# A change to a kernel

A Trainium2 kernel in raw Bass. Each change is traced through the code before it is run; then its result is given, and at the end why.

## The inputs

From the reference program:

~~~python
kernel_name = 'mk_adj_resnorm_d4_adj_r2_64a9f6'
~~~

The reference program's inputs, by name, type and shape:

~~~text
x: float32 [64, 128, 128]
adj: int32 [64, 128, 128]
nodemask: float32 [64, 128]
L0_gnn_W_fwd: float32 [128, 128]
L0_gnn_W_bwd: float32 [128, 128]
L0_gnn_W_loop: float32 [128, 128]
L0_gnn_Wg_fwd: float32 [128, 128]
L0_gnn_Wg_bwd: float32 [128, 128]
L0_gnn_Wg_loop: float32 [128, 128]
L0_gnn_b_fwd: float32 [39, 128]
L0_gnn_b_bwd: float32 [39, 128]
L0_gnn_b_loop: float32 [1, 128]
L0_gnn_bg_fwd: float32 [39, 128]
L0_gnn_bg_bwd: float32 [39, 128]
L0_gnn_bg_loop: float32 [1, 128]
L1_gnn_W: float32 [128, 128]
L1_gnn_a_1: float32 [128, 1]
L1_gnn_a_2: float32 [128, 1]
L1_gnn_a_12: float32 [128, 128]
L1_gnn_W_1: float32 [128, 128]
L1_gnn_W_2: float32 [128, 128]
L2_gnn_Wq: float32 [128, 128]
L2_gnn_bq: float32 [128]
L2_gnn_Wk: float32 [128, 128]
L2_gnn_bk: float32 [128]
L2_gnn_Wv: float32 [128, 128]
L2_gnn_bv: float32 [128]
L2_gnn_Wo: float32 [128, 128]
L2_gnn_bo: float32 [128]
L3_gnn_W: float32 [128, 128]
L3_gnn_a: float32 [32]
~~~

## The kernel

This version passes the check below. Parts that the changes do not touch are left out, as marked.

~~~python
from contextlib import ExitStack
import concourse.bass as bass
from concourse import mybir
F32 = mybir.dt.float32
BF16 = mybir.dt.bfloat16
I32 = mybir.dt.int32
ALU = mybir.AluOpType
ACT = mybir.ActivationFunctionType
AX = mybir.AxisListType
GRAPHS, N, D = 64, 128, 128
LAYERS = 4
G = 4
BATCHES = GRAPHS // G
W = G * D
HEADS = 8
HD = D // HEADS
HP = 32
HQ = 4
ALPHA = 0.2
EPS = 1e-5
MASKED = -1e30
LOWEST = -3e38
REL_LAST = 40
RELS = REL_LAST - 1
def need(eng, sem, value):
    if not isinstance(value, int) or value > 0:
        eng.wait_ge(sem, value)
def need_or(eng, sem, value, before, count):
    if isinstance(value, int) and value <= 0:
        eng.wait_ge(before, count)
    else:
        eng.wait_ge(sem, value)
SELECTOR_STEPS = (5, 7, 8, 9, 11, 12, 13, 17)
POOL_SET = 17
LEFT, ENTERED = (2, 4), 5
AHEAD, BEHIND = 4, 14
LAP, EARLY = 6, 2
def graph(t):
    return 0 <= t < GRAPHS
def real(b):
    return not isinstance(b, int) or 0 <= b < BATCHES
def every_batch(eng, body, before=False, after=0):
    for b in range(-1 if before else 0, BATCHES + after):
        body(b, b % 2, b // 2)
def later_layers(layer1, enter, layer2, layer3):
    for t in range(BATCHES + 1):
        layer1(t)
    enter()
    for t in range(1, ENTERED):
        layer2(t)
        if t in LEFT:
            layer1(BATCHES + 2 + LEFT.index(t))
    two_layers(layer2, layer3)
def two_layers(layer2, layer3):
    for t in range(ENTERED, GRAPHS):
        layer2(t)
    for t in range(GRAPHS + BEHIND):
        layer2(GRAPHS + t)
        layer3(t)
def build(nc, t, out):
    ctx = ExitStack()
    with ctx:
        def sb(name, shape, dt=F32):
            return ctx.enter_context(nc.sbuf_tensor(name, shape, dt))
        sems = {}
        def sem(name):
            if name not in sems:
                sems[name] = ctx.enter_context(nc.semaphore(name))
            return sems[name]
        def loaded(what, b):
            return (sem(f"{what}_loaded{b}"), 16) if b < BATCHES // 2 else (sem(f"loaded{b}"), 32)
        quad = ctx.enter_context(nc.psum_tensor("quad", [128, 2048], F32))
        pair = [quad[:, i * 1024:i * 1024 + 1024] for i in range(2)]
        pair += [ctx.enter_context(nc.psum_tensor(f"pair{i}", [128, 1024], F32))[:] for i in range(2, 4)]
        bank = [pair[i // 2][:, i % 2 * 512:i % 2 * 512 + 512] for i in range(8)]
        def cols(i, n=D):
            return slice(i * n, i * n + n)
# ... lines 78 to 84 left out
        NAT = ["L0_gnn_W_loop", "L0_gnn_Wg_loop", "L1_gnn_W", "L1_gnn_a_12", "L2_gnn_Wq", "L2_gnn_Wk",
# ... lines 86 to 110 left out
        bil = sb("bil", [128, 128])
        wa1 = sb("wa1", [128, 128])
        gT = {k: sb(f"gT_{k}", [128, 128]) for k in ("loop", "fwd", "bwd")}
        qT_w = sb("qT_w", [128, 128])
        kT_w = sb("kT_w", [128, 128])
        vT_w = sb("vT_w", [128, 128])
        oT_w = sb("oT_w", [128, 128])
        a3_prod = sb("a3_prod", [128, 2 * D])
        a3_sum = sb("a3_sum", [128, 2 * HEADS])
        wh_w = sb("wh_w", [128, D + 2 * HEADS])
        X = sb("X", [128, GRAPHS * D])
        mask1 = sb("mask1", [128, GRAPHS * N], BF16)
        mask2 = sb("mask2", [128, GRAPHS * N], BF16)
        top = sb("top", [128, BATCHES])
        topmost = sb("topmost", [128, 1])
        toprow = sb("toprow", [1, 1])
        flag = sb("flag", [1, 1], I32)
        gx = sb("gx", [128, D])[:]
        xg = sb("xg", [128, D])
        xT = [sb(f"xT{s}", [128, W]) for s in range(2)]
        yb = [sb(f"yb{s}", [128, W]) for s in range(4)]
        bn = [sb(f"bn{s}", [128, G * 6]) for s in range(2)]
        mv = [sb(f"mv{s}", [128, G * 3]) for s in range(2)]
        ln = [sb(f"ln{s}", [128, 2 * G]) for s in range(2)]
        loopm = [sb(f"loopm{s}", [128, W]) for s in range(2)]
        hg = [sb(f"hg{s}", [128, 2 * W]) for s in range(2)]
        vals = [sb(f"vals{s}", [128, W]) for s in range(2)]
        work = [sb(f"work{s}", [128, 2 * W]) for s in range(2)]
        uT = [hg[s][:, 0:W] for s in range(2)]
        y2 = [hg[s][:, W:2 * W] for s in range(2)]
        small_t = vals
        lk = [work[s][:, 0:W] for s in range(2)]
        e1 = loopm
        pT1 = [work[s][:, W:2 * W] for s in range(2)]
        elu = [sb(f"elu{s}", [128, W]) for s in range(2)]
        xw1 = [sb(f"xw1{s}", [128, W]) for s in range(2)]
        z1 = [sb(f"z1{s}", [128, W]) for s in range(2)]
        nm1 = [sb(f"nm1{s}", [128, G]) for s in range(2)]
        den1 = [sb(f"den1{s}", [128, G]) for s in range(2)]
        rd1 = [sb(f"rd1{s}", [128, G]) for s in range(2)]
        y2x = [sb(f"y2x{s}", [128, G * (D + 1)]) for s in range(2)]
        qT = [uT[s] for s in range(2)]
        arena = sb("arena", [128, 16 * W])
        adj = arena[:].bitcast(I32)
        P2 = [arena[:, cols(i, 2 * W)] for i in range(3)]
# ... lines 156 to 168 left out
        def v3(ap, a):
            return ap.rearrange("p (a c) -> p a c", a=a)
        def x_of(b):
            return X[:, bass.ts(b, W)]
        def adj_of(b):
            return adj[:, bass.ts(b, W)]
        def heads_of(mask, b, g):
            return mask[:, bass.ts(G * b + g, N)].unsqueeze(1).broadcast_to([128, HQ, N])
        def terms_of(b):
            return mask1[:, bass.ts(b % 2, (G - 1) * HEADS * N)]
        def graphs_of(b):
            return terms_of(b).rearrange("p (h g c) -> p g h c", h=HEADS, g=G - 1)
        def y_of(L, b):
            return yb[(b + 2) % 4 if L == 3 else b % 2]
        def z_of(g, n):
            return bank[6 + g // 2][:, g % 2 * (D + 1):g % 2 * (D + 1) + n]
        def first_k(b):
            return bank[1] if b < 0 else bank[7]
        def first_q(b):
            return bank[2] if b < 0 else bank[7]
        def rows_of(t):
            return RING3[t % 5]
        def attend_bank(g):
            return bank[7] if g < GRAPHS - 7 else bank[6]
        def turned(g):
            return pair[0] if g in (GRAPHS - 4, GRAPHS - 2) else pair[2]
        def pv_bank(g):
            return bank[6] if g < GRAPHS - 1 else bank[4]
        def proj(t):
            return bank[0] if t < 0 else bank[5] if t == 0 else bank[6]
        def out_bank(b):
            return bank[5] if b == BATCHES - 2 else bank[6]
        prep = []
        def add(dst, lhsT, rhs=None, after=-1):
            prep.append((dst, lhsT, rhs, after))
            return len(prep) - 1
# ... lines 205 to 227 left out
        def prep_bank(i):
            return bank[(1, 2, 6, 7)[i % 4]]
        def prep_copies(eng, copy, steps):
            for i in steps:
                dst = prep[i][0]
                eng.wait_ge(sem("prep_mm"), i + 1)
                copy(dst, prep_bank(i)[:, 0:dst.shape[-1]]).then_inc(sem("prep"), 1)
        def prep_pe(pe, steps):
            for i in steps:
                dst, lhsT, rhs, after = prep[i]
                need(pe, sem("prep"), max(after + 1, i - 3))
                o = prep_bank(i)[:, 0:dst.shape[-1]]
                if rhs is None:
                    last = nc.tensor.transpose(o, lhsT, identf[:])
                else:
                    last = nc.tensor.matmul(o, lhsT, rhs, start=True, stop=True)
                last.then_inc(sem("prep_mm"), 1)
            pe.wait_ge(sem("prep"), steps[-1] + 1)
# ... lines 246 to 251 left out
        rel = sb("rel", [128, 1])
        gmv, gbn, gln = mv[0][:, 0:2], bn[0][:, 0:6], vals[0][:, 2 * D:2 * D + 3]
        STEPS = GRAPHS * (RELS + 1)
        def read_flag(eng):
            eng.wait_ge(sem("flag_set"), 1)
            return eng.value_load(flag[0:1, 0:1], min_val=0, max_val=1)
        def if_general(eng, value, body):
            with eng.If(value > 0):
                eng.wait_ge(sem("L0_norm_done"), BATCHES)
                body(eng)
                eng.wait_ge(sem("G_again"), 16 * BATCHES)
        def general_steps(eng, step, bias=None):
            step(0, 0, True, 0)
            with eng.Fori(1, GRAPHS) as g:
                step(g, g, True, 0)
            with eng.Fori(0, RELS) as r:
                if bias:
                    bias(r)
                with eng.Fori(0, GRAPHS) as g:
                    step(GRAPHS * (r + 1) + g, g, False, r)
        def general_sync(sp, value):
            def body(sp):
                def bias(r):
                    sp.wait_ge(sem("G_hg"), GRAPHS * (r + 1))
                    for i, n in enumerate(("b_fwd", "bg_fwd", "b_bwd", "bg_bwd")):
                        src = t[f"L0_gnn_{n}"][bass.ds(r, 1), :].rearrange("a d -> (a d)").partition_broadcast(128)
                        sp.dma_start(gbias[:, cols(i)], src).then_inc(sem("G_bias"), 16)
                def load(i, g, loop, r):
                    need(sp, sem("G_sum"), i)
                    sp.dma_start(gx, t["x"][bass.ds(g, 1)].rearrange("g n d -> (g n) d")).then_inc(sem("G_x"), 16)
                    sp.dma_start(ga, t["adj"][bass.ds(g, 1)].rearrange("g n d -> (g n) d")).then_inc(sem("G_adj"), 16)
                general_steps(sp, load, bias)
                def again(g):
                    sp.wait_ge(sem("G_sum"), STEPS)
                    need(sp, sem("G_y"), g)
                    sp.dma_start(gx, t["x"][bass.ds(g, 1)].rearrange("g n d -> (g n) d")).then_inc(sem("G_x"), 16)
                    sp.wait_ge(sem("G_norm"), g + 1)
                    sp.dma_start(X[:, bass.ts(g, D)], xg[:]).then_inc(sem("G_kept"), 16)
# ... lines 290 to 296 left out
        def find_flag(dve):
            dve.wait_ge(sem("top_mm"), 1)
            nc.vector.tensor_reduce(toprow[:], bank[0][0:1, 0:128], AX.X, ALU.max).then_inc(sem("top_set"), 1)
            dve.wait_ge(sem("top_set"), 2)
            nc.vector.tensor_scalar(flag[:], toprow[:], 1.0, None, ALU.is_ge).then_inc(sem("flag_set"), 1)
# ... lines 302 to 306 left out
                def bias(r):
                    dve.wait_ge(sem("G_onehot"), GRAPHS * (r + 1))
                    dve.wait_ge(sem("G_bias"), 64 * (r + 1))
                    nc.vector.tensor_scalar(rel[:], rel[:], 1.0, None, ALU.add).then_inc(sem("G_rel"), 1)
# ... lines 311 to 353 left out
        def masks_of_heads(dve):
            dve.wait_ge(sem("params"), sems["n_params"])
            dve.wait_ge(sem("pool_ready"), 1)
            nc.vector.tensor_reduce(evenodd[:], headmask[:].rearrange("p (a b) -> p b a", b=2), AX.X, ALU.add)\
              .then_inc(sem("kmask_set"), 1)
            dve.wait_ge(sem("kmask_set"), 1)
            nc.vector.tensor_scalar(bk2[:], evenodd[:], qk_bias[:, 1:2], None, ALU.mult).then_inc(sem("kmask_set"), 1)
# ... lines 361 to 373 left out
        def general_act(act, value):
            def body(act):
                prep_copies(act, nc.scalar.copy, range(usual, len(prep)))
                def step(i, g, loop, r):
                    act.wait_ge(sem("G_hg"), i + 1)
                    gate = v3(ghg, 4)[:, 1:(2 if loop else 4):2, :]
                    nc.scalar.activation(gate, gate, ACT.Sigmoid).then_inc(sem("G_gate"), 1)
                general_steps(act, step)
            if_general(act, value, body)
# ... lines 383 to 406 left out
            def body(pool):
                def norm(g):
                    need(pool, sem("G_kept"), 16 * g)
                    pool.wait_ge(sem("G_stats"), g + 1)
                    nc.gpsimd.tensor_tensor(gln[:, 2:3], gln[:, 1:2], neghalf[:, 0:1], ALU.pow)
                    pool.drain()
                    nc.gpsimd.tensor_scalar(xg[:], yb[0][:, 0:D], gln[:, 0:1], gln[:, 2:3], ALU.add, ALU.mult)\
                      .then_inc(sem("G_norm"), 1)
                norm(0)
                with pool.Fori(1, GRAPHS) as g:
                    norm(g)
            if_general(pool, value, body)
        @block.sync
        def _(sp):
            for b in range(BATCHES):
                sp.dma_start(v3(x_of(b), G), t["x"][bass.ts(b, G)].rearrange("g n d -> n g d"))\
                  .then_inc(loaded("x", b)[0], 16)
                sp.dma_start(v3(adj_of(b), G), t["adj"][bass.ts(b, G)].rearrange("g n m -> n g m"))\
                  .then_inc(loaded("adj", b)[0], 16)
            general_sync(sp, read_flag(sp))
            sp.wait_ge(sem("pool_set"), POOL_SET)
            sp.wait_ge(sem("L1_logits_mm"), BATCHES)
            for i in range(2 * (G - 1)):
                sp.dma_start(graphs_of(i // (G - 1))[:, i % (G - 1)], v3(sel1[:], HEADS)).then_inc(sem("L3_terms"), 16)
            sp.wait_ge(sem("L3_terms"), 32 * (G - 1))
            def terms(b):
                sp.wait_ge(sem("L3_eT"), b + 1)
                need(sp, sem("L3_s_mm"), G * (b - 1))
                for part in range(3):
                    row = 32 * part + 2 * HEADS
                    sp.dma_start(terms_of(b)[row:row + 1, :].rearrange("p (h c) -> p h c", h=HEADS),
                                 eT[b % 2][32 * part:32 * part + HEADS, D:]).then_inc(sem("L3_terms"), 16)
            for b in range(4):
                terms(b)
            for b in range(BATCHES):
                if real(b + 4):
                    terms(b + 4)
                if b < BATCHES - 1:
                    sp.wait_ge(sem("L3_norm_done"), b + 1)
                    sp.dma_start(out[bass.ts(b, G)].rearrange("g n d -> n g d"), v3(x_of(b), G)).then_inc(sem("stored"), 16)
            sp.wait_ge(sem("last_norm"), 1)
            sp.dma_start(out[GRAPHS - G:GRAPHS - 1].rearrange("g n d -> n g d"), v3(x_of(BATCHES - 1)[:, 0:3 * D], G - 1))              .then_inc(sem("stored"), 16)
            sp.wait_ge(sem("last_norm"), 2)
            sp.dma_start(out[GRAPHS - 1], x_of(BATCHES - 1)[:, cols(G - 1)]).then_inc(sem("stored"), 16)
            sp.wait_ge(sem("stored"), 16 * (BATCHES + 1))
        def norm_pow(pool, L, b, s, turn):
            pool.wait_ge(sem(f"L{L}_stats_done"), b + 1)
            nc.gpsimd.tensor_tensor(ln[s][:, G:2 * G], ln[s][:, G:2 * G], neghalf[:], ALU.pow)\
              .then_inc(sem("rstd"), 1)
            pool.wait_ge(sem("rstd"), BATCHES * L + b + 1)
        def norm_scale(L, b, s, graphs):
            for g in graphs:
                last = nc.gpsimd.tensor_scalar(x_of(b)[:, cols(g)], y_of(L, b)[:, cols(g)], ln[s][:, g:g + 1],
                                               ln[s][:, G + g:G + g + 1], ALU.add, ALU.mult)
            if g == G - 1:
                last.then_inc(sem(f"L{L}_norm_done"), 1)
        def norm_pool(pool, L, b, s, turn):
            norm_pow(pool, L, b, s, turn)
            norm_scale(L, b, s, range(G))
        def y_slot_free(dve, L, b):
            if L == 3:
                if b in (2, 3):
                    dve.wait_ge(sem("L2_norm_done"), BATCHES - 3 + b)
                need(dve, sem("L3_norm_done"), b - 3)
            elif b < 2:
                if L > 0:
                    dve.wait_ge(sem(f"L{L - 1}_norm_done"), BATCHES - 1 + b)
            else:
                dve.wait_ge(sem(f"L{L}_norm_done"), b - 1)
        def stats_nodes(dve, L, b, s, graphs):
            dve.wait_ge(sem(f"L{L}_y_done"), b + 1)
            for g in graphs:
                nc.vector.bn_stats(bn[s][:, cols(g, 6)], y_of(L, b)[:, cols(g)])
        def stats_done(dve, L, s):
            dve.drain()
            for g in range(G):
                nc.vector.bn_aggr(mv[s][:, 3 * g:3 * g + 2], bn[s][:, cols(g, 6)])
            dve.drain()
            m = v3(mv[s][:], G)
            nc.vector.tensor_reduce(ln[s][:, 0:G], m[:, :, 0:1], AX.X, ALU.add, negate=True)
            nc.vector.tensor_reduce(ln[s][:, G:2 * G], m[:, :, 1:3], AX.X, ALU.add).then_inc(sem(f"L{L}_stats_done"), 1)
        def stats_dve(dve, L, b, s):
            stats_nodes(dve, L, b, s, range(G))
            stats_done(dve, L, s)
        @block.gpsimd
        def _(pool):
# ... lines 493 to 497 left out
            def select(out_, pattern, base, op=ALU.not_equal, fill=1.0, step=1):
                nonlocal steps
                nc.gpsimd.affine_select(out=out_, in_=out_, compare_op=op, fill=fill, base=base,
                                        pattern=pattern, channel_multiplier=step).then_inc(sem("pool_set"), 1)
                steps += 1
                pool.wait_ge(sem("pool_set"), steps)
# ... lines 504 to 523 left out
            def layer0(b, s, turn):
                if b == BATCHES - 1:
                    value.append(read_flag(pool))
                norm_pool(pool, 0, b, s, turn)
# ... lines 528 to 530 left out
            def layer1(t):
# ... lines 532 to 544 left out
                if real(b):
                    norm_scale(1, b, b % 2, range(G))
            def residual(b):
                pool.wait_ge(sem("L1_elu"), b + 1)
                nc.gpsimd.tensor_tensor(yb[b % 2][:], elu[b % 2][:], x_of(b), ALU.add)\
                  .then_inc(sem("L1_y_done"), 1)
            def enter():
                norm_pool(pool, 1, BATCHES - 3, (BATCHES - 3) % 2, 0)
                layer2(0)
                residual(BATCHES - 2)
            def selectors(k):
# ... lines 556 to 563 left out
                elif k % 2:
                    select(v3(sel2[:], HEADS), [[-1, HEADS], [0, 128]], -32 * (k // 2 - 1))
                else:
                    select(v3(sel1[:], HEADS), [[-1, HEADS], [0, 128]], -32 * (k // 2 - 1) - HEADS)
            def layer2(t):
                if t in SELECTOR_STEPS:
                    selectors(SELECTOR_STEPS.index(t))
                if graph(t):
                    pool.wait_ge(sem("L2_max"), t + 1)
                    nc.gpsimd.tensor_tensor(v3(P2[t % 3], HEADS), v3(P2[t % 3], HEADS),
                                            nmx2[t % 2][:].unsqueeze(2).broadcast_to([128, HEADS, N]), ALU.add)\
                      .then_inc(sem("L2_less_max"), 1)
                b, j = t // G, t % G
                if j == 2 and real(b):
                    if b == 0:
                        pool.wait_ge(sem("bo_set"), 1)
                    pool.wait_ge(sem("L2_xT_mm"), b + 1)
                    x = v3(x_of(b), G)
                    nc.gpsimd.tensor_tensor(x, x, bo2[:].unsqueeze(1).broadcast_to([128, G, D]), ALU.add)\
                      .then_inc(sem("L2_x_bo"), 1)
                b, j = t // G - 3, t % G
                if j == 3 and real(b):
                    norm_pow(pool, 2, b, b % 2, b // 2)
                    norm_scale(2, b, b % 2, (0, 1))
                if j == 0 and real(b - 1):
                    norm_scale(2, b - 1, (b - 1) % 2, (2, 3))
            def last_graphs(k, end):
                b, s = BATCHES - 1, (BATCHES - 1) % 2
                rstd = ln[s][:, G:2 * G]
                pool.wait_ge(sem("last_stats"), end)
                nc.gpsimd.tensor_tensor(rstd[:, k:end], rstd[:, k:end], neghalf[:, k:end], ALU.pow).then_inc(sem("rstd"), 1)
                pool.wait_ge(sem("rstd"), LAYERS * BATCHES - 1 + (2 if k else 1))
                for i in range(k, end):
                    last = nc.gpsimd.tensor_scalar(x_of(b)[:, cols(i)], y_of(3, b)[:, cols(i)], ln[s][:, i:i + 1],
                                                   rstd[:, i:i + 1], ALU.add, ALU.mult)
                last.then_inc(sem("last_norm"), 1)
            def layer3(t):
                if graph(t - 1):
                    pool.wait_ge(sem("L3_max"), t)
                    p = rows_of(t - 1)
                    nc.gpsimd.tensor_tensor(v3(p, HEADS), v3(p, HEADS),
                                            nmx2[(t - 1) % 2][:].unsqueeze(2).broadcast_to([128, HEADS, N]), ALU.subtract)\
                      .then_inc(sem("L3_less_max"), 1)
                b, j = t // G, t % G
                if j == 0 and real(b - 2) and b - 2 < BATCHES - 1:
                    pool.wait_ge(sem("L3_on"), G * (b - 1))
                    y = y_of(3, b - 2)
                    nc.gpsimd.tensor_tensor(y[:], y[:], x_of(b - 2), ALU.add).then_inc(sem("L3_y_done"), 1)
                if j == 3 and real(b - 2) and b - 2 < BATCHES - 1:
                    norm_pow(pool, 3, b - 2, b % 2, b // 2)
                    if t != GRAPHS - 1:
                        norm_scale(3, b - 2, b % 2, (0, 1))
                if j == 0 and real(b - 3) and b - 3 < BATCHES - 1:
                    norm_scale(3, b - 3, (b - 3) % 2, range(G) if t == GRAPHS else (2, 3))
                if t == GRAPHS + 5:
                    last_graphs(0, G - 1)
                if t == GRAPHS + 6:
                    last_graphs(G - 1, G)
            later_layers(layer1, enter, layer2, layer3)
        @block.scalar
        def _(act):
            def row(ap, n):
                return ap.rearrange("a n -> (a n)").partition_broadcast(128) if len(ap.shape) == 2 else ap.partition_broadcast(128)
            def col(ap):
                return ap.rearrange("n a -> n a") if len(ap.shape) == 2 else ap.unsqueeze(1)
            act.dma_start(nat["L0_gnn_W_loop"], t["L0_gnn_W_loop"][:, :]).then_inc(sem("L0_params"), 16)
            act.dma_start(nat["L0_gnn_Wg_loop"], t["L0_gnn_Wg_loop"][:, :]).then_inc(sem("L0_params"), 16)
            act.wait_ge(sem("pool_set"), 1)
            for part in range(3):
                at = slice(32 * part, 32 * part + 1)
                for half, n in enumerate(("b_loop", "bg_loop")):
                    act.dma_start(bias_rest[at, cols(half)], t[f"L0_gnn_{n}"][:, :]).then_inc(sem("bias_loaded"), 16)
            nc.scalar.activation(act_warm[:], minus_one[:], ACT.Sigmoid)
            loads = [(nat[n], t[n][:, :]) for n in NAT[2:]]
            loads += [(a_cols[:, 0:1], col(t["L1_gnn_a_1"])), (a_cols[:, 1:2], col(t["L1_gnn_a_2"])),
# ... lines 639 to 671 left out
            def exponential(b):
                act.wait_ge(sem("L1_less_max"), b + 1)
                need(act, sem("L1_pT_mm"), b - 1)
                nc.scalar.activation(e1[b % 2][:], lk[b % 2], ACT.Exp).then_inc(sem("L1_exp"), 1)
            def negative(b):
                act.wait_ge(sem("L1_z"), b + 1)
                need(act, sem("L1_y_done"), b - 1)
                nc.scalar.activation(elu[b % 2][:], z1[b % 2][:], ACT.Relu, bias=minus_one[:], scale=-1.0).then_inc(sem("L1_neg"), 1)
            def negative_exp(b):
                act.wait_ge(sem("L1_neg"), b + 1)
                nc.scalar.activation(elu[b % 2][:], elu[b % 2][:], ACT.Exp, scale=-1.0).then_inc(sem("L1_elu_exp"), 1)
            def transposed_out(b):
                act.wait_ge(sem("L1_pT_mm"), b + 1)
                need(act, sem("L1_z_mm"), b - 1)
                nc.scalar.copy(pT1[b % 2], bank[4]).then_inc(sem("L1_pT"), 1)
            def queries_in(b):
                act.wait_ge(sem("L2_xT_mm"), b + 1)
                if b == 0:
                    act.wait_ge(sem("L1_xw_mm"), BATCHES - 1)
                elif b == 1:
                    act.wait_ge(sem("L1_xw_mm"), BATCHES)
                else:
                    act.wait_ge(sem("L2_v_mm"), b - 1)
                nc.scalar.copy(xT[b % 2][:], proj(G * (b - 1))).then_inc(sem("L2_xT"), 1)
            def keys_out(b):
                act.wait_ge(sem("L2_k_mm"), b + 1)
                need(act, sem("L2_s_mm"), G * (b - 1))
                if b == 0:
                    act.wait_ge(sem("kmask_set"), 2)
                    act.wait_ge(sem("mask2_made"), BATCHES)
                k = kk[b % 2].rearrange("p (g e n) -> p e g n", g=G, e=2)
                for e in range(2):
                    last = nc.scalar.activation(k[:, e], v3(first_k(b - 1), G), ACT.Identity, bias=bk2[:, e:e + 1],
                                                scale=evenodd[:, e:e + 1])
                last.then_inc(sem("L2_k"), 1)
            def queries_out(b):
                act.wait_ge(sem("L2_q_mm"), b + 1)
                need(act, sem("L2_s_mm"), G * (b - 1))
                nc.scalar.activation(qT[b % 2], first_q(b - 1), ACT.Identity, bias=qk_bias[:, 2:3],
                                     scale=HD ** -0.5).then_inc(sem("L2_q"), 1)
            def enter():
                exponential(BATCHES - 1)
                keys_out(0)
                queries_out(0)
                transposed_out(BATCHES - 1)
                negative(BATCHES - 2)
                negative_exp(BATCHES - 2)
                layer2(0)
# ... lines 720 to 762 left out
            def slope(t):
                if graph(t):
                    act.wait_ge(sem("L3_s_mm"), t + 1)
                    need(act, sem("L3_max"), t - 1)
                    nc.scalar.activation(t3[t % 2], pair[t % 2], ACT.Relu, scale=ALPHA - 1.0).then_inc(sem("L3_scaled"), 1)
            def layer2(t):
# ... lines 769 to 792 left out
                if j == 3 and real(b + 1):
                    queries_out(b + 1)
                if graph(t - 3):
                    act.wait_ge(sem("L2_pv_mm"), t - 2)
                    need(act, sem("L2_out_mm"), t - 4)
                    nc.scalar.copy(oT[(t - 3) % 2][:], pv_bank(t - 3)[:, 0:2 * N]).then_inc(sem("L2_oT"), 1)
                if graph(t - 1):
                    act.wait_ge(sem("L2_less_max"), t)
                    p = P2[(t - 1) % 3]
                    nc.scalar.activation(p, p, ACT.Exp).then_inc(sem("L2_exp"), 1)
                if graph(t - 2):
                    act.wait_ge(sem("L2_pT_mm"), t - 1)
                    need(act, sem("L2_pv_mm"), t - 3)
                    nc.scalar.copy(pT2[t % 2], pair[2]).then_inc(sem("L2_pT"), 1)
            def values_out(b):
                act.wait_ge(sem("L3_v_mm"), b + 1)
                need(act, sem("L3_pv_mm"), G * (b - 1))
                nc.scalar.copy(vx[b % 2][:].rearrange("p (a c) -> p a c", c=HP)[:, :, 0:HD],
                               v3(bank[6], G * HEADS)).then_inc(sem("L3_v"), 1)
            def heads_out(g):
                act.wait_ge(sem("L3_pv_mm"), g + 1)
                need(act, sem("L3_out_mm"), g - 1)
                nc.scalar.copy(oT[g % 2][:], attend_bank(g)[:, 0:2 * N]).then_inc(sem("L3_oT"), 1)
            def exp_of(t):
                if graph(t):
                    act.wait_ge(sem("L3_less_max"), t + 1)
                    p = rows_of(t)
                    nc.scalar.activation(p, p, ACT.Exp).then_inc(sem("L3_exp"), 1)
            def layer3(t):
                g = t - 5
                if graph(g):
                    act.wait_ge(sem("L3_pT_mm"), g + 1)
                    need(act, sem("L3_pv_mm"), g - 1)
                    nc.scalar.copy(pT2[g % 2], turned(g)).then_inc(sem("L3_pT"), 1)
                if t >= GRAPHS:
                    exp_of(t - 3)
                b, k = (t + AHEAD - 1) // G, (t + AHEAD - 1) % G
                if real(b) and b > 0:
                    if k == 0 and b > 1:
                        act.wait_ge(sem("L3_xT_mm"), b + 1)
                        need(act, sem("L3_v_mm"), b - 1)
                        nc.scalar.copy(xT[b % 2][:], bank[6]).then_inc(sem("L3_xT"), 1)
                if t == 4:
                    values_out(1)
                if t >= EARLY:
                    slope(t)
                if graph(g):
                    heads_out(g)
                if t < GRAPHS:
                    exp_of(t - 3)
            later_layers(layer1, enter, layer2, layer3)
        def split_e(dve, b, o):
            e = v3(o[:, 0:G * 2 * HEADS], G)
            dve.wait_ge(sem("L3_e_mm"), b + 1)
            need(dve, sem("L3_eT_mm"), b)
            for part in range(3):
                at = v3(ep[:], G)[:, :, 32 * part:32 * part + 2 * HEADS]
                need(dve, sem("L3_split"), 5 * b + 2 * part)
                nc.vector.tensor_copy(at, e).then_inc(sem("L3_split"), 1)
                if part < 2:
                    dve.wait_ge(sem("L3_split"), 5 * b + 2 * part + 1)
                    nc.vector.tensor_tensor(e, e, at, ALU.subtract).then_inc(sem("L3_split"), 1)
        @block.vector
        def _(dve):
            for s in range(2):
                nc.vector.memset(v3(mv[s][:], G)[:, :, 2:3], EPS)
            nc.vector.memset(bias3[:], 0.0).then_inc(sem("dve_set"), 1)
            for s in range(2):
                nc.vector.memset(vx[s][:], 0.0).then_inc(sem("dve_set"), 1)
            dve.wait_ge(sem("dve_set"), 3)
            for s in range(2):
                nc.vector.memset(vx[s][:].rearrange("p (a c) -> p a c", c=HP)[:, :, HD:HD + 1], 1.0)
            dve.wait_ge(sem("dve_set"), 1)
            dve.wait_ge(sem("bias_loaded"), 96)
            for part in range(3):
                row = slice(32 * part, 32 * part + 1)
                nc.vector.tensor_copy(bias_part[:], bias_rest[:]).then_inc(sem("bias_split"), 1)
                dve.wait_ge(sem("bias_split"), 2 * part + 1)
                last = nc.vector.tensor_copy(v3(bias3[row, :], 2), bias_part[row, :].unsqueeze(1).broadcast_to([1, 2, 2 * D]))
                if part < 2:
                    last = nc.vector.tensor_tensor(bias_rest[:], bias_rest[:], bias_part[:], ALU.subtract)
                last.then_inc(sem("bias_split"), 1)
                if part < 2:
                    dve.wait_ge(sem("bias_split"), 2 * part + 2)
            def layer0(b, s, turn):
                if real(b):
# ... lines 879 to 890 left out
                if real(b - 1):
                    dve.wait_ge(sem("L0_z_mm"), b)
                    y_slot_free(dve, 0, b - 1)
                    nc.vector.scalar_tensor_tensor(yb[1 - s][:], bank[3], 0.0, x_of(b - 1), ALU.max, ALU.add)\
                      .then_inc(sem("L0_y_done"), 1)
                    if b == BATCHES - 1:
# ... lines 897 to 928 left out
            def elu_sum(b):
                s = b % 2
                dve.wait_ge(sem("L1_elu_exp"), b + 1)
                nc.vector.scalar_tensor_tensor(elu[s][:], z1[s][:], -1.0, elu[s][:], ALU.max, ALU.add)\
                  .then_inc(sem("L1_elu"), 1)
            def normalised(b):
                s = b % 2
                dve.wait_ge(sem("L1_z_mm"), b + 1)
                nc.vector.reciprocal(rd1[s][:].rearrange("p (i g) -> p i g", i=2), v3(pair[3], 2)[:, :, D:2 * D + 2:D + 1])\
                  .then_inc(sem("L1_rden"), 1)
                dve.wait_ge(sem("L1_rden"), b + 1)
                for g in range(G):
                    last = nc.vector.scalar_tensor_tensor(z1[s][:, cols(g)], z_of(g, D), rd1[s][:, g:g + 1],
                                                          xw1[s][:, cols(g)], ALU.mult, ALU.add)
                last.then_inc(sem("L1_z"), 1)
            def enter():
                stats_dve(dve, 1, BATCHES - 3, (BATCHES - 3) % 2)
                layer2(0)
                elu_sum(BATCHES - 2)
                normalised(BATCHES - 1)
            def terms_out(b):
                dve.wait_ge(sem("L3_eT_mm"), b + 1)
                need(dve, sem("L3_s_mm"), G * (b - 1))
                nc.vector.tensor_copy(eT[b % 2][:], bank[6].bitcast(BF16)[:, 0:W]).then_inc(sem("L3_eT"), 1)
            def leaky_max(t):
                if graph(t):
                    p = rows_of(t)
                    if 2 <= t <= 4:
# ... lines 957 to 966 left out
            def layer2(t):
# ... lines 968 to 972 left out
                if t == GRAPHS + 3:
                    terms_out(1)
                if graph(t):
                    p = P2[t % 3].rearrange("p (s e n) -> p s e n", s=4, e=2)
                    s = quad[:].rearrange("p (s e n) -> p s e n", s=4, e=4)[:, :, 0:2]
# ... lines 978 to 983 left out
                if j == 2 and real(b - 3):
                    stats_done(dve, 2, (b - 3) % 2)
                if graph(t):
                    dve.wait_ge(sem("L2_masked"), t + 1)
                    need(dve, sem("L2_less_max"), t - 1)
                    nc.vector.tensor_reduce(nmx2[t % 2][:], v3(P2[t % 3], HEADS), AX.X, ALU.max, negate=True)\
                      .then_inc(sem("L2_max"), 1)
                g = t - 4
                if graph(g):
                    o = bank[7][:, 0:2 * N].rearrange("p (h c) -> p h c", h=HEADS)
                    dve.wait_ge(sem("L2_out_mm"), g + 1)
                    nc.vector.reciprocal(rd3[g % 2][:], o[:, :, HD]).then_inc(sem("L2_rden"), 1)
                    if g % G == 0:
                        need(dve, sem("L2_onT_mm"), g // G - 1)
                    dve.wait_ge(sem("L2_rden"), g + 1)
                    nc.vector.tensor_tensor(v3(on[g // G % 2][:, cols(g % G)], HEADS), o[:, :, 0:HD],
                                            rd3[g % 2][:].unsqueeze(2).broadcast_to([128, HEADS, HD]), ALU.mult)\
                      .then_inc(sem("L2_on"), 1)
                if j < 2 and real(b - 3):
                    stats_nodes(dve, 2, b - 3, (b - 3) % 2, (2 * j, 2 * j + 1))
                last = b - 2 == BATCHES - 1
                if j == (0 if last else 2) and real(b - 2):
                    dve.wait_ge(sem("L2_onT_mm"), b - 1)
                    need(dve, sem("L2_o_mm"), b - 2)
                    nc.vector.tensor_copy(onT, out_bank(b - 2)).then_inc(sem("L2_onT"), 1)
                if j == (1 if last else 3) and real(b - 2):
                    dve.wait_ge(sem("L2_o_mm"), b - 1)
                    dve.wait_ge(sem("L2_x_bo"), b - 1)
                    y_slot_free(dve, 2, b - 2)
                    nc.vector.tensor_tensor(yb[b % 2][:], out_bank(b - 2), x_of(b - 2), ALU.add).then_inc(sem("L2_y_done"), 1)
            def last_graphs(k):
                b, s = BATCHES - 1, (BATCHES - 1) % 2
                y, m = y_of(3, b)[:, cols(k)], mv[s][:, 3 * k:3 * k + 3]
                if k == 0:
                    dve.wait_ge(sem("L3_norm_done"), BATCHES - 2)
                dve.wait_ge(sem("L3_on"), GRAPHS - G + k + 1)
                nc.vector.tensor_tensor(y, y, x_of(b)[:, cols(k)], ALU.add).then_inc(sem("last_y"), 1)
                dve.wait_ge(sem("last_y"), k + 1)
                nc.vector.bn_stats(bn[s][:, cols(k, 6)], y)
                dve.drain()
                nc.vector.bn_aggr(m[:, 0:2], bn[s][:, cols(k, 6)])
                dve.drain()
                nc.vector.tensor_reduce(ln[s][:, k:k + 1], m[:, 0:1], AX.X, ALU.add, negate=True)
                nc.vector.tensor_reduce(ln[s][:, G + k:G + k + 1], m[:, 1:3], AX.X, ALU.add).then_inc(sem("last_stats"), 1)
            def layer3(t):
                g = t - 6
                o = bank[7][:, 2 * N:4 * N].rearrange("p (h c) -> p h c", h=HEADS)
                if graph(g):
                    if g % G == 0:
                        y_slot_free(dve, 3, g // G)
                    dve.wait_ge(sem("L3_out_mm"), g + 1)
                    nc.vector.reciprocal(rd3[g % 2][:], o[:, :, HD]).then_inc(sem("L3_rden"), 1)
                    dve.wait_ge(sem("L3_rden"), g + 1)
                    nc.vector.tensor_tensor(v3(y_of(3, g // G)[:, cols(g % G)], HEADS), o[:, :, 0:HD],
                                            rd3[g % 2][:].unsqueeze(2).broadcast_to([128, HEADS, HD]), ALU.mult)\
                      .then_inc(sem("L3_on"), 1)
                b, k = (t + AHEAD - 1) // G, (t + AHEAD - 1) % G
                if k == 2 and real(b) and b > 1:
                    terms_out(b)
                b, j = t // G, t % G
                if t > EARLY:
                    leaky_max(t - 1)
                b, k = (t + AHEAD - 1) // G, (t + AHEAD - 1) % G
                if k == 3 and real(b) and b > 1:
                    dve.wait_ge(sem("L3_v_mm"), b + 1)
                    need(dve, sem("L3_pv_mm"), G * (b - 1))
                    nc.vector.tensor_copy(vx[b % 2][:].rearrange("p (a c) -> p a c", c=HP)[:, :, 0:HD],
                                          v3(bank[6], G * HEADS)).then_inc(sem("L3_v"), 1)
                if k == 1 and real(b) and b > 1:
                    split_e(dve, b, bank[6])
                b = t // G
                if j == 3 and real(b - 2) and b - 2 < BATCHES - 1:
                    stats_done(dve, 3, b % 2)
                if graph(g) and g >= GRAPHS - G:
                    last_graphs(g - GRAPHS + G)
                if j in (1, 2) and real(b - 2) and b - 2 < BATCHES - 1:
                    stats_nodes(dve, 3, b - 2, b % 2, (2 * j - 2, 2 * j - 1))
            later_layers(layer1, enter, layer2, layer3)
        @block.tensor
        def _(pe):
            mm = nc.tensor.matmul
            pe.wait_ge(sem("ident"), 1)
            pe.wait_ge(sem("L0_params"), 32)
            prep_pe(pe, range(first))
            def transposes(dst, src, n):
                for i in range(n):
                    last = nc.tensor.transpose(dst[:, cols(i)], src[:, cols(i)], identf[:])
                return last
            def layer0(b, s, turn):
                if real(b + 1):
                    pe.wait_ge(*loaded("x", b + 1))
                    need(pe, sem("L0_xT"), b + 1)
                    transposes(bank[0], x_of(b + 1), G).then_inc(sem("L0_xT_mm"), 1)
                if real(b):
                    pe.wait_ge(sem("L0_xT"), b + 1)
# ... lines 1079 to 1103 left out
            def layer1(t):
# ... lines 1105 to 1112 left out
                if real(t):
                    pe.wait_ge(sem("L0_norm_done"), t + 1)
                    need(pe, sem("L1_xT"), t)
                    transposes(bank[0], x_of(t), G).then_inc(sem("L1_xT_mm"), 1)
                if t == BATCHES:
                    pe.wait_ge(sem("L1_norm_done"), 1)
                    pe.wait_ge(sem("L1_xT"), BATCHES)
                    transposes(proj(-G), x_of(0), G).then_inc(sem("L2_xT_mm"), 1)
                if real(b):
                    pe.wait_ge(sem("L1_uT"), b + 1)
# ... lines 1123 to 1142 left out
            def turn_p(b):
                pe.wait_ge(sem("L1_exp"), b + 1)
                need(pe, sem("L1_pT"), b)
                transposes(bank[4], e1[b % 2], G).then_inc(sem("L1_pT_mm"), 1)
            def aggregate(b):
                pe.wait_ge(sem("L1_pT"), b + 1)
                pe.wait_ge(sem("L1_xw"), b + 1)
                need(pe, sem("L1_z"), b)
                for g in range(G):
                    last = mm(z_of(g, D + 1), pT1[b % 2][:, cols(g)], y2x[b % 2][:, cols(g, D + 1)], start=True, stop=True)
                last.then_inc(sem("L1_z_mm"), 1)
            def enter():
                turn_p(BATCHES - 1)
                pe.wait_ge(sem("L1_xw"), BATCHES)
                layer2(0)
                aggregate(BATCHES - 1)
            def scores(t):
                b, j = t // G, t % G
                if not graph(t):
                    return
                if j == 0:
# ... lines 1164 to 1182 left out
            def logit_terms(b, o):
                for i in range(G):
                    last = mm(o[:, cols(i, 2 * HEADS)], xT[b % 2][:, cols(i)], wh_w[:, D:], start=True, stop=True)
                last.then_inc(sem("L3_e_mm"), 1)
            def terms_back(b, o):
                pe.wait_ge(sem("L3_split"), 5 * (b + 1))
                for i in range(G):
                    last = nc.tensor.transpose(o.bitcast(BF16)[:, cols(i)], ep[:, cols(i)], identb[:])
                last.then_inc(sem("L3_eT_mm"), 1)
            def values(b, o):
                for i in range(G):
                    last = mm(o[:, cols(i)], xT[b % 2][:, cols(i)], wh_w[:, 0:D], start=True, stop=True)
                last.then_inc(sem("L3_v_mm"), 1)
            def back(b):
                if b < BATCHES - 2:
                    need(pe, sem("L2_oT"), G * (b + 2))
                elif b == BATCHES - 2:
                    pe.wait_ge(sem("L2_pT"), GRAPHS)
                else:
                    pe.wait_ge(sem("L3_v"), 2)
                pe.wait_ge(sem("L2_on"), G * (b + 1))
                transposes(out_bank(b), on[b % 2], G).then_inc(sem("L2_onT_mm"), 1)
            def project_out(b):
                pe.wait_ge(sem("L2_onT"), b + 1)
                for g in range(G):
                    last = mm(out_bank(b)[:, cols(g)], onT[:, cols(g)], oT_w[:], start=True, stop=True)
                last.then_inc(sem("L2_o_mm"), 1)
            def layer2(t):
# ... lines 1211 to 1299 left out
                if j == 0 and real(b + 1):
                    pe.wait_ge(sem("L1_norm_done"), b + 2)
                    need(pe, sem("L2_oT"), t - 2)
                    need(pe, sem("L2_y_done"), b - 2)
                    transposes(proj(t), x_of(b + 1), G).then_inc(sem("L2_xT_mm"), 1)
                if t == GRAPHS - 4:
                    pe.wait_ge(sem("L2_norm_done"), 1)
                    pe.wait_ge(sem("L2_oT"), t - 2)
                    pe.wait_ge(sem("L2_y_done"), b - 2)
                    transposes(proj(t), x_of(0), G).then_inc(sem("L3_xT_mm"), 1)
                if t == GRAPHS + 2:
                    back(BATCHES - 2)
# ... lines 1312 to 1319 left out
            def turn_over(g):
                if not graph(g):
                    return
                pe.wait_ge(sem("L3_exp"), g + 1)
                if g == GRAPHS - 4:
                    pe.wait_ge(sem("L3_max"), GRAPHS - 1)
                else:
                    need_or(pe, sem("L3_pT"), g - 1 if g > GRAPHS - 4 else g, sem("L2_y_done"), BATCHES - 1)
                for i in range(2):
                    last = transposes(turned(g)[:, cols(i, W)], rows_of(g)[:, cols(i, W)], HQ)
                last.then_inc(sem("L3_pT_mm"), 1)
            def layer3(t):
# ... lines 1332 to 1339 left out
                        need(pe, sem("L3_on"), g)
# ... lines 1341 to 1353 left out
                if graph(g):
                    pe.wait_ge(sem("L3_oT"), g + 1)
                    if g >= GRAPHS - 7:
                        pe.wait_ge(sem("L3_on"), g)
                    transposes(bank[7][:, 2 * N:4 * N], oT[g % 2], 2).then_inc(sem("L3_out_mm"), 1)
                b, k = (t + AHEAD) // G, (t + AHEAD) % G
                if real(b) and b > 0:
                    o = bank[6]
                    if k == 0:
# ... lines 1363 to 1366 left out
                        if b == 2:
                            pe.wait_ge(sem("L2_onT"), BATCHES)
                        transposes(o, x_of(b), G).then_inc(sem("L3_xT_mm"), 1)
                    if k == 1:
                        pe.wait_ge(sem("L3_xT"), b + 1)
# ... lines 1372 to 1382 left out
def kernel(**inputs):
# ... lines 1384 to 1388 left out
    for name, value in inputs.items():
        a = np.ascontiguousarray(value)
        arrays[f"in_{name}"] = a
        handles[name] = nc.dram_tensor(f"in_{name}", a.shape, mybir.dt.from_np(a.dtype), kind="ExternalInput").ap()
    out = nc.dram_tensor("out", (GRAPHS, N, D), F32, kind="ExternalOutput").ap()
# ... lines 1394 to 1397 left out
~~~

## The check

Each version is built for the chip and then run in the instruction-level simulator with its race detector on. The run must end, and the outputs must be finite and agree with the reference within bounds. A version can fail by a data race, a semaphore race, a deadlock, NaN or inf, wrong values, a read of memory that it has not written, or a refusal by the build. The simulator fills memory that was never written with NaN and refuses most reads of bytes that still belong to an earlier tile.

## Change 1, to the kernel above

~~~diff
--- before.py
+++ after.py
@@ -129,9 +129,9 @@
         xg = sb("xg", [128, D])
         xT = [sb(f"xT{s}", [128, W]) for s in range(2)]
         yb = [sb(f"yb{s}", [128, W]) for s in range(4)]
-        bn = [sb(f"bn{s}", [128, G * 6]) for s in range(2)]
-        mv = [sb(f"mv{s}", [128, G * 3]) for s in range(2)]
-        ln = [sb(f"ln{s}", [128, 2 * G]) for s in range(2)]
+        bn = [sb(f"bn{s}", [128, G * 6]) for s in range(3)]
+        mv = [sb(f"mv{s}", [128, G * 3]) for s in range(3)]
+        ln = [sb(f"ln{s}", [128, 2 * G]) for s in range(3)]
         loopm = [sb(f"loopm{s}", [128, W]) for s in range(2)]
         hg = [sb(f"hg{s}", [128, 2 * W]) for s in range(2)]
         vals = [sb(f"vals{s}", [128, W]) for s in range(2)]
@@ -588,7 +588,7 @@
                 if j == 0 and real(b - 1):
                     norm_scale(2, b - 1, (b - 1) % 2, (2, 3))
             def last_graphs(k, end):
-                b, s = BATCHES - 1, (BATCHES - 1) % 2
+                b, s = BATCHES - 1, 2
                 rstd = ln[s][:, G:2 * G]
                 pool.wait_ge(sem("last_stats"), end)
                 nc.gpsimd.tensor_tensor(rstd[:, k:end], rstd[:, k:end], neghalf[:, k:end], ALU.pow).then_inc(sem("rstd"), 1)
@@ -606,6 +606,9 @@
                       .then_inc(sem("L3_less_max"), 1)
                 b, j = t // G, t % G
                 if j == 0 and real(b - 2) and b - 2 < BATCHES - 1:
+                    if t == GRAPHS:
+                        norm_scale(3, b - 3, (b - 3) % 2, range(G))
+                        return
                     pool.wait_ge(sem("L3_on"), G * (b - 1))
                     y = y_of(3, b - 2)
                     nc.gpsimd.tensor_tensor(y[:], y[:], x_of(b - 2), ALU.add).then_inc(sem("L3_y_done"), 1)
@@ -614,7 +617,7 @@
                     if t != GRAPHS - 1:
                         norm_scale(3, b - 2, b % 2, (0, 1))
                 if j == 0 and real(b - 3) and b - 3 < BATCHES - 1:
-                    norm_scale(3, b - 3, (b - 3) % 2, range(G) if t == GRAPHS else (2, 3))
+                    norm_scale(3, b - 3, (b - 3) % 2, (2, 3))
                 if t == GRAPHS + 5:
                     last_graphs(0, G - 1)
                 if t == GRAPHS + 6:
@@ -1012,10 +1015,8 @@
                     y_slot_free(dve, 2, b - 2)
                     nc.vector.tensor_tensor(yb[b % 2][:], out_bank(b - 2), x_of(b - 2), ALU.add).then_inc(sem("L2_y_done"), 1)
             def last_graphs(k):
-                b, s = BATCHES - 1, (BATCHES - 1) % 2
+                b, s = BATCHES - 1, 2
                 y, m = y_of(3, b)[:, cols(k)], mv[s][:, 3 * k:3 * k + 3]
-                if k == 0:
-                    dve.wait_ge(sem("L3_norm_done"), BATCHES - 2)
                 dve.wait_ge(sem("L3_on"), GRAPHS - G + k + 1)
                 nc.vector.tensor_tensor(y, y, x_of(b)[:, cols(k)], ALU.add).then_inc(sem("last_y"), 1)
                 dve.wait_ge(sem("last_y"), k + 1)
@@ -1054,6 +1055,10 @@
                 b = t // G
                 if j == 3 and real(b - 2) and b - 2 < BATCHES - 1:
                     stats_done(dve, 3, b % 2)
+                if t == GRAPHS + 1:
+                    y = y_of(3, b - 2)
+                    dve.wait_ge(sem("L3_on"), G * (b - 1))
+                    nc.vector.tensor_tensor(y[:], y[:], x_of(b - 2), ALU.add).then_inc(sem("L3_y_done"), 1)
                 if graph(g) and g >= GRAPHS - G:
                     last_graphs(g - GRAPHS + G)
                 if j in (1, 2) and real(b - 2) and b - 2 < BATCHES - 1:
~~~

### Trace

1. The diff, hunk by hunk.
- Hunk 1: `bn`, `mv` and `ln` grow from two tensors each to three, giving new SBUF tensors bn2, mv2 and ln2.
- Hunk 2: Pool `last_graphs` takes `s = 2` in place of `(BATCHES - 1) % 2`, so it uses `ln[2]`.
- Hunk 3: Pool `layer3` at `t == GRAPHS` runs `norm_scale(3, b - 3, ..., range(G))` and returns, so its add for batch 14 is gone.
- Hunk 4: the `range(G) if t == GRAPHS` choice is removed.
- Hunk 5: Vector `last_graphs` takes `s = 2` and loses its wait on `L3_norm_done` at `BATCHES - 2`.
- Hunk 6: Vector `layer3` at `t == GRAPHS + 1` waits on `L3_on`, adds x to y for batch `b - 2`, and increments `L3_y_done`.

2. Space. The new tensors hold 24, 12 and 8 fp32 per partition, which is 96 + 48 + 32 = 176 bytes before padding. The full total cannot be formed because allocations are left out, and the growth is small.

3. Pool at t = 64. There b = 16 and j = 0. The `L3_less_max` block for graph 63 comes before the return, so it still runs. `real(14)` and 14 < 15 hold, so `norm_scale(3, 13, 1, range(G))` runs. It ends with g = 3 and increments `L3_norm_done` for batch 13. The return skips the j == 3 block (false), the j == 0 block for b - 3 = 13 (just performed) and the tests for t = 69 and 70 (false). At t = 63, `norm_pow(3, 13, ...)` ran and the `t != GRAPHS - 1` test left all four graphs for t = 64. Nothing is done twice or lost except the add, which hunk 6 takes over. At t = 68, b = 17, `real(15)` holds but 15 < 15 fails, and b - 3 = 14 gives `norm_scale(3, 14, 0, (2, 3))`. At t = 67, (0, 1) were done.

4. The moved add. On Vector at t = 65, b = 16, so y is `y_of(3, 14)` = `yb[0]` and the wait is `L3_on` >= 60. Graph g = 59 is handled at the top of the same step and raises `L3_on` to 60, so the wait can be met. Then j = 1 calls `stats_nodes(dve, 3, 14, 0, (0, 1))`, which waits for `L3_y_done` >= 15. The count is 14 from Pool (batches 0 to 13) plus one from Vector. The add is placed before that wait, so there is no deadlock. All operands are fp32 SBUF on Vector at partition 0, so they are legal and start in one quadrant.

5. Could Pool and Vector increments of `L3_y_done` meet one wait in two orders? Pool's 14th increment is the batch 13 add at t = 60. Vector waits for `L3_y_done` >= 14 in `stats_nodes` at t = 61, before its own increment at t = 65. The 15 is therefore reached only by Vector's increment, and the wait at 14 only by Pool's.

6. Does x of batch 14 exist, ordered, for Vector's read? Pool wrote it in layer 2's `norm_scale(2, 14, ...)`. Graph 56's scores come from that data: PE transposes `x_of(b)`, and `xT`, values, exponentials and `L3_out_mm` follow before `L3_on`. The wait inside that PE block is in left-out lines of `layer3`, but graphs 56 to 59 cannot be correct without it. Pool's later write to the same x is `norm_scale(3, 14, ...)`, after `L3_stats_done` >= 15, which Vector posts after the add.

7. Does removing Pool's add drop an ordering on `ln[0]`? Vector's `stats_done(dve, 3, 0)` at t = 67 overwrites `ln[0]`, last read by Pool in `norm_scale(3, 12, 0, (2, 3))` at t = 60. Formerly batch 14's `L3_y_done` came from Pool after that. Now a different chain is needed. Pool at t = 61 issues the add for graph 60 and increments `L3_less_max` to 61. ACT's `exp_of(60)` waits for it, `turn_over(60)` waits for `L3_exp` >= 61, and the transposed copy, PV and output steps lead to `L3_out_mm` >= 61. Vector waits for that at t = 66, a step before the write. Each Q7 core takes its share of an instruction only after the earlier ones, and an instruction's completion needs all eight cores, so the t = 60 reads precede. This holds.

8. The removed `L3_norm_done` >= 14. It protected slot 1 of `ln`, which batch 13 still had in use by Pool. With `s = 2`, `last_graphs` writes `bn[2]`, `mv[2]` and `ln[2]` instead, which batch 13 never touches. The y target `y_of(3, 15)` is `yb[17 % 4]` = `yb[1]`, last used by batch 11. `y_slot_free(dve, 3, 15)` waits for `L3_norm_done` >= 12, so that one is covered too.

9. Pool `last_graphs`. `rstd` counts reach 63 with `norm_pow(3, 14)` at t = 67. The two calls at t = 69 and 70 wait for 64 and 65, unchanged. `ln[2][:, G:2*G]` columns k to end are written by Vector before `last_stats` reaches `end`: three for `last_graphs(0, 3)`, four for the second.

10. Who writes each byte of the new slot 2 before it is read? In Vector `last_graphs(0)` at t = 66:
- `bn_stats` writes `bn[2][:, 0:6]` and `bn_aggr` reads it, with a drain between.
- `bn_aggr` writes `m[:, 0:2]`, which is `mv[2][:, 0:2]`.
- The mean reduce reads `m[:, 0:1]`, which has been written.
- The second reduce reads `m[:, 1:3]`, which is `mv[2]` columns 1 and 2.

Column 2 is the epsilon column. Its writer is `for s in range(2): nc.vector.memset(v3(mv[s][:], G)[:, :, 2:3], EPS)`, which covers `mv[0]` and `mv[1]` only. The diff leaves that `range(2)` as it was.

11. Could a left-out line write `mv[2]` column 2? Those lines are unchanged and come from a version whose `mv` has two elements, so an explicit `mv[2]` could not be there. The printed alias `gmv` uses `mv[0][:, 0:2]`. The printed lines show no writer for columns 2, 5, 8 and 11 of mv2. With k = 0 the reduce adds the variance to an unwritten word; the simulator holds NaN there. The same happens for k = 1, 2 and 3.

12. Consequence if the run went on. `ln[2][:, 4:5]` would be NaN, `pow` would keep it NaN, and all of graph 60's output rows would be NaN, then graphs 61 to 63. The earliest event is the read itself.

13. Weighing. The re-timed add, the early return, the shared semaphore and the dropped wait all close. The unwritten epsilon column is met on every schedule, at Vector t = 66, in the reduce over `m[:, 1:3]`. The forecast is a read of never-written SBUF, with NaN as its direct result (E is the nearest alternative name for the same event).

Verdict before the run: it reads memory that it has not written, or goes out of bounds (chance of passing: 3 in 100).

### Result

The version read memory that it had not written, or went out of bounds.

~~~text
RuntimeError: Attempt to read data for sbuf tensor mv2 (id: 69) accessed memory that's partially uninitialized
~~~

## Trying a fix

Step 10 found it: the message's `mv2` is `mv[2]`, whose epsilon columns no printed line fills because the memset loop stops at `range(2)`. The repair must write them, so the loop should cover all three tensors; `bn[2]` and `ln[2]` are written before use.

~~~diff
--- before.py
+++ after.py
@@ -858,5 +858,5 @@
         @block.vector
         def _(dve):
-            for s in range(2):
+            for s in range(3):
                 nc.vector.memset(v3(mv[s][:], G)[:, :, 2:3], EPS)
             nc.vector.memset(bias3[:], 0.0).then_inc(sem("dve_set"), 1)
~~~

The third memset writes columns 2, 5, 8 and 11 of `mv[2]` on Vector at the start, long before `last_graphs(0)`, whose drains order the reduce after it. No semaphore count or space total changes. The remaining risk is a race that the first stop hid, in the moved add or around `ln[0]` without the Pool add. The `L3_less_max` chain and the `L3_y_done` waits cover both, so a pass is likely. Chance of passing: 88 in 100.

The patched version passed the check.

The run confirms that the patched version passes the simulator's check; it was not run on a chip. It cures the fault: the intended epsilon is now in all four triples of `mv[2]`. It adds no wait and gives up no part of the change. The printed lines show no other setup loop to mend, since `bn` and `ln` have no column set up beforehand. The moved add and the dropped wait passed only together with the rest, so neither is proven alone.

## Why change 1 failed

The deciding rule is that most reads of unwritten bytes are refused, the one reported here among them; it comes from the check's statement and the message. The message names no instruction, so the variance reduce at k = 0 is the likely reader: of its two columns, `bn_aggr` writes one.

Before the change, `s = (BATCHES - 1) % 2` selected `mv[1]`, whose epsilon was set.

By the code a chip would be harmed too (not run): leftover contents would enter the variance of graphs 60 to 63, making their scaling arbitrary.

The trace in hindsight. The forecast was right. Step 10 decided it by asking who writes the epsilon column of `mv[2]`, and step 11 closed the search.

One detail needs correcting. Step 7 says "issues the add for graph 60"; the Pool `layer3` line for graph 60 uses `ALU.subtract`. The chain through `L3_less_max` at 61 is unaffected.

Step 6 rests on left-out PE lines and partly on a guess ("cannot be correct without it"). Step 7 also crosses left-out PE lines between `L3_pT` and `L3_oT`. The failing run may have stopped before those points were tested. The pass of the patched version, which keeps the moved add and the dropped wait, supports them in the simulator only. The trace named no second fault, and the run showed none.

To carry over. When a change adds a slot to a set of buffers and points code at it, check each setup loop over the old slot count, above all one that writes a constant column such as `EPS` which the per-step code reads but does not write.
